# A change to a kernel

A Trainium2 kernel in raw Bass. Each change is traced through the code before it is run; then its result is given, and at the end why.

## The inputs

From the reference program:

~~~python
kernel_name = 'mk_adaln_ffn_d2_seqx_r4_fa6ca3'
~~~

The reference program's inputs, by name, type and shape:

~~~text
x: float32 [4, 512, 512]
cond_2048: float32 [4, 512]
L0_cond_W_ih: float32 [512, 1536]
L0_cond_W_hh: float32 [512, 1536]
L0_cond_b_ih: float32 [1536]
L0_cond_b_hh: float32 [1536]
L0_ffn_weight: float32 [512, 512]
L0_ffn_lora_A: float32 [8, 16, 512]
L0_ffn_lora_B: float32 [8, 512, 16]
L0_ffn_router_w: float32 [8, 512]
L1_ffn_gate_w: float32 [8, 512]
L1_ffn_gate_b: float32 [8]
L1_ffn_w1: float32 [8, 1024, 512]
L1_ffn_b1: float32 [8, 1024]
L1_ffn_w2: float32 [8, 512, 512]
L1_ffn_b2: float32 [8, 512]
~~~

## The kernel

This version passes the check below. Parts that the changes do not touch are left out, as marked.

~~~python
import numpy as np
import concourse.bass as bass
from concourse import mybir
from contextlib import ExitStack
F32 = mybir.dt.float32
F16 = mybir.dt.float16
I32 = mybir.dt.int32
U32 = mybir.dt.uint32
ACT = mybir.ActivationFunctionType
ALU = mybir.AluOpType
B, T, D = 4, 512, 512
P = 128
K = D // P
TB = 64
NB = T // TB
N = B * TB
G3 = 3 * K
E = 8
RANK = 16
HALF = (K * 2 * D + K * D) // 2
HEAD = 12
ITERS = 4
STEPS = (TB - HEAD) // ITERS
CHUNK = 768
CONV = 2 * 2 * HALF // CHUNK
GIB = G3 * N
SPAN = 8
LAP = 2 * SPAN
LAPS = TB // LAP
assert LAPS * 4 == 2 * E and LAPS == B and 2 * LAPS == NB
TT = N // P
LORA_SCALE = 32.0 / RANK
AS, WS = 16.0, 64.0
PS = AS * WS
YS = AS / (PS * PS)
LEAD = 8
FREE = LEAD - 1
ORDER = [("up", 0), ("up", 1), ("down", 0), ("up", 2), ("down", 1), ("up", 3), ("down", 2),
         ("up", 4), ("down", 3), ("up", 5), ("down", 4), ("up", 6), ("down", 5), ("up", 7),
         ("down", 6), ("down", 7)]
EARLY = 3
BASE_CUT = (0, 0, 20, 36, 48)
PARTS = ((0, 0), (1, 0), (0, 1))
UP = [(half, k, w, a) for half in range(2) for k in range(K) for w, a in PARTS]
DOWN = [(h, w, a) for h in range(K) for w, a in PARTS]
LOW = [(t, k, w, a) for t in range(TT) for k in range(K) for w, a in PARTS]
GI = [(k, w, a) for k in range(K) for w, a in PARTS]
BASE = [(o, k, w, a) for o in range(K) for k in range(K) for w, a in PARTS]
SIZE = {"up": len(UP), "down": len(DOWN), "gi": len(GI)}
def pieces(order, slots):
    flat = [(kind, i, j) for kind, i in order for j in range(SIZE[kind])]
    return [flat[s * len(flat) // slots:(s + 1) * len(flat) // slots] for s in range(slots)]
def ended(slots, kind):
    return [[i for k, i, j in slot if k == kind and j == SIZE[kind] - 1] for slot in slots]
def adaln_ffn_kernel(nc, x, h0, grid, w_ih, w_hh, b_ih, b_hh, w_base, lora_a, lora_b, w_router,
                     w_gate, b_gate, w_moe, b1, b2, ident, sel_all, iota_e, iota_f, out):
    scratch = nc.dram_tensor("moe_split", (2 * E, P, 2, HALF), F16).ap()
    gates_in = nc.dram_tensor("gates_in", (NB, P, GIB), F32).ap()
    ctx = ExitStack()
    with ctx:
        def sb(name, shape, dt):
            return ctx.enter_context(nc.sbuf_tensor(name, shape, dt))
        def pb(name):
            return ctx.enter_context(nc.psum_tensor(name, [P, 512], F32))
        def sem(name):
            return ctx.enter_context(nc.semaphore(name))
        whh = sb("whh", [P, 2, K, 3 * D], F16)
        wih = sb("wih", [P, 2, K, 3 * D], F16)
        wm = sb("wm", [P, 2, 2, 2, HALF], F16)
        wbase = sb("wbase", [P, 2, K, D], F16)
        wla = sb("wla", [P, 2, K, P], F16)
        wlb = sb("wlb", [P, 2, D], F16)
        gm = sb("gm", [P, 2, B, K, D], F16)
        wr = sb("wr", [P, K, E], F32)
        wg = sb("wg", [P, K, E], F32)
        bg16 = sb("bg16", [P, E], F32)
        idt = sb("idt", [P, P], F32)
        sela = sb("sela", [E, E, P], F16)
        iote = sb("iote", [P, E], F32)
        iotf = sb("iotf", [P, 2 * K], F32)
        bi = sb("bi", [P, G3], F32)
# ... lines 82 to 85 left out
        b2s = sb("b2s", [E, 2, D], F16)
        gi = sb("gi", [P, 2 * GIB + TB], F32)
        xr = sb("xr", [P, K, N], F32)
        hf = sb("hf", [P, K, B, TB], F32)
        hx = sb("hx", [P, K, N], F32)
        hxs = sb("hxs", [P, 2, K, N], F16)
        x1 = sb("x1", [P, K, N], F32)
        x1s = sb("x1s", [P, 2, K, N], F16)
        xs = (hxs, x1s)
        wb = sb("wb", [P, 2, N], F32)
        stage_l0 = sb("stage_l0", [P, K * D], F32)
        stage_grid = sb("stage_grid", [P, 3 * D], F32)
        axw = sb("axw", [P, TT, E, RANK], F32)
        axs = sb("axs", [P, 2, N], F16)
        glu = sb("glu", [P, 2, N], F32)
        lin = sb("lin", [P, 2, N], F32)
# ... lines 102 to 120 left out
        tw = sb("tw", [P, 3, TT, E], F32)
        wt = sb("wt", [E, 2, N], F16)
        hf_cols = hf[:, :, :, :].rearrange("p k b t -> p k (b t)")
        sela32 = hf[0:E].rearrange("p k b t -> p (k b t)").rearrange("p (e n) -> p e n", n=P)
        b2f = hx[0:E, 0:2, :].rearrange("p k n -> p (k n)")
        wm32 = [wm[:, i].rearrange("p a b n -> p (a b n)").bitcast(F32) for i in range(2)]
        st_la = glu[:, :, :].rearrange("p k n -> p (k n)")
# ... lines 128 to 137 left out
        bank_acc = [pb(f"bank_acc{i}") for i in range(2)]
# ... lines 139 to 143 left out
        p_wb = bank_wb[:, :].rearrange("p (e n) -> p e n", n=N)
# ... lines 145 to 156 left out
        S = {n: sem(n) for n in names}
# ... lines 158 to 165 left out
        TOP_CHAIN = 2 + 4 * TT
        GRU_CHAIN = 9
        GRID_CHAIN = 11 + 7 * K
        PAIR = pieces(ORDER, STEPS)
        UPS = ended(PAIR, "up")
        GIS = pieces([("gi", m) for m in range(G3)], SPAN)
        GI_ENDS = ended(GIS, "gi")
        def part_of(w, q):
            return w.rearrange("p (k n) -> p k n", k=K)[:, :, q * D:(q + 1) * D]
        def apart(engine):
            engine.sem_inc(passed[engine.engine], 1)
        @block.sync
        def _(sp):
# ... lines 179 to 192 left out
            def at(i):
                return bass.ds(i, 1) if not isinstance(i, int) else slice(i, i + 1)
            def load_x(v):
                sp.wait_ge(S["x_split"], v)
                sp.dma_start(xr[:, :, :], x[at(v * (NB - 1) % NB)]).then_inc(S["x_in"], 16)
            def load_half(n, par):
                sp.dma_start(wm32[0][:, par * HALF:(par + 1) * HALF], w_moe[at(n)]).then_inc(stage_in[par], 16)
# ... lines 200 to 206 left out
            for dst, src in ((stage_l0[:, :], w_base), (st_la, lora_a), (st_lb, lora_b)):
                sp.dma_start(dst, src).then_inc(S["l0_in"], 16)
            def lap(it, more):
                for q in range(4):
                    v = it * 2 + (1 + q // 2)
                    if more and q % 2 == 0:
                        load_x(v + 2)
                    if more and q == 1:
                        sp.wait_ge(S["grid_chain"], it * GRID_CHAIN + 2)
                        sp.dma_start(g_in, grid[at(it + 1)].to_broadcast([P, D])).then_inc(S["grid_in"], 16)
                    n = it * 4 + q
                    sp.wait_ge(S["moe_lo"], (it * 4 + (q + 1)) * (HALF // CHUNK))
                    sp.dma_start(scratch[at(n)], wm[:, 1, q % 2]).then_inc(stored[q % 2], 16)
                    if more or q < 2:
                        load_half(it * 4 + (q + 2), q % 2)
                    if more:
                        sp.wait_ge(S["gi_done"], v * G3 + (q % 2 + 1) * (G3 // 2))
                        sl = slice((q % 2) * GIB // 2, (q % 2 + 1) * GIB // 2)
                        sp.dma_start(gates_in[at(v * (NB - 1) % NB), :, sl],
                                     gi[:, GIB + sl.start:GIB + sl.stop]).then_inc(gi_stored[q % 2], 16)
# ... lines 227 to 229 left out
            for par in range(2):
                sp.wait_ge(stored[par], 16 * E + 16)
                sp.wait_ge(gi_stored[par], 16 * (NB - 2) + 16)
            experts = scratch.rearrange("(e h) p l n -> e p h (l n)", h=2)
            def ffn_block(f, gi_next, x_next):
                if gi_next:
                    sp.wait_ge(S["h_ready"], f * TB + (TB + 1))
                    sp.dma_start(gi[:, bass.ds(f % 2 * GIB, GIB)],
                                 gates_in[at(f + 2)]).then_inc(S["gi_in"], 16)
                with sp.Fori(0, ITERS) as it:
                    for e in range(2):
                        sp.wait_ge(S["down_mm"], f * 32 + it * 8 + K * (e + 1))
                        sp.dma_start(wm[:, e].rearrange("p h l n -> p h (l n)"),
                                     experts[bass.ds(it * 2 + e, 1)]).then_inc(w_in[e], 16)
                if x_next:
                    sp.wait_ge(S["x1_done"], f * 2 + 2)
# ... lines 246 to 251 left out
            ffn_block(NB - 1, False, False)
            sp.wait_ge(S["out_stored"], 16 * NB + 16)
        @block.tensor
        def _(pe):
            mm = nc.tensor.matmul
            def gru(t, early=None):
                pe.wait_ge(S["h_ready"], t + 1)
                for g in (0, 2, 1):
                    if g == 1 and early:
                        early()
                    for j in range(K):
                        col = (g * K + j) * P
                        for k in range(K):
                            for w in range(2):
                                last = mm(pg[g][:, j], whh[:, w, k, col:col + P], hs[:, k],
                                          start=(k == 0 and w == 0), stop=(k == K - 1 and w == 1))
                    last.then_inc(S["gates_mm"], 1)
            def gi_piece(v, par, m, j):
                k, w, a = GI[j]
                if j == 0 and not (isinstance(v, int) and v * G3 + m < len(gi_bank)):
                    pe.wait_ge(S["gi_done"], v * G3 + (m + 1 - len(gi_bank)))
                i = mm(gi_bank[m % len(gi_bank)][:, 0:N], wih[:, w, k, m * P:(m + 1) * P],
                       xs[par][:, a, k],
                       start=(j == 0), stop=(j == len(GI) - 1))
                if j == len(GI) - 1:
                    i.then_inc(S["gi_mm"], 1)
            def up_piece(f, it, i, j):
                half, k, w, a = UP[j]
                e, tile = i // K, i % K
                if j == 0:
                    if tile == 0:
                        pe.wait_ge(w_in[e], (f * ITERS + it + 1) * 16)
                    if i == 0:
                        pe.wait_ge(S["sample_lo"], f + 2)
                    pe.wait_ge(S["act_done"], f * 32 + it * 8 + (i + FREE))
                at = k * 2 * D + half * D + tile * P
                r = mm(bank_up[i % 2][:, half * N:(half + 1) * N],
                       wm[:, e, at // HALF, w, at % HALF:at % HALF + P], hxs[:, a, k],
                       start=(k == 0 and w == 0 and a == 0), stop=(k == K - 1 and a == 1))
                if j == len(UP) - 1:
                    r.then_inc(S["up_mm"], 1)
            def down_piece(f, it, i, j):
                hh, w, a = DOWN[j]
                e, tile = i // K, i % K
                if j == 0:
                    pe.wait_ge(S["y_lo"], f * 32 + it * 8 + (i + 1 + LEAD))
                at = K * 2 * D + tile * D + hh * P
                r = mm(bank_acc[hh // 2][:, (hh % 2) * N:(hh % 2 + 1) * N],
                       wm[:, e, at // HALF, w, at % HALF:at % HALF + P], ys[:, i % 2, a],
                       start=False, stop=False, skip_group_check=True)
                if j == len(DOWN) - 1:
                    r.then_inc(S["down_mm"], 1)
            def base(f, first, last_):
                for o, k, w, a in BASE[first:last_]:
                    mm(bank_up[o // 2][:, (o % 2) * N:(o % 2 + 1) * N], wbase[:, w, k, o * P:(o + 1) * P], hxs[:, a, k],
                       start=(o % 2 == 0 and k == 0 and w == 0 and a == 0), stop=False, skip_group_check=True)
            def sample(first, last_):
                for l in range(first, last_):
                    for b in range(B):
                        dst = bank_acc[l // 2][:, (l % 2) * N + b * TB:(l % 2) * N + (b + 1) * TB]
                        for k in range(K):
                            for w, a in PARTS:
                                i = mm(dst, gm[:, w, b, k, l * P:(l + 1) * P], x1s[:, a, k, b * TB:(b + 1) * TB],
                                       start=(k == 0 and w == 0 and a == 0), stop=(k == K - 1 and a == 1))
                i.then_inc(S["sample_mm"], 1)
            def logits(w):
                for tt in range(TT):
                    for k in range(K):
                        i = mm(p_log[:, tt], hx[:, k, tt * P:(tt + 1) * P], w[:, k], start=(k == 0), stop=(k == K - 1))
                i.then_inc(S["router_mm"], 1)
            def head(s, f):
                if s == 0:
                    pe.wait_ge(S["h_hi"], f + 1)
                    pe.wait_ge(S["hx_copied"], f + 1)
                    logits(wr)
                if s == 1:
                    pe.wait_ge(S["h_lo"], f + 1)
                    for tt, k, w, a in LOW:
                        i = mm(bank_acc[0][:, tt * P:(tt + 1) * P], hxs[:, a, k, tt * P:(tt + 1) * P], wla[:, w, k],
                               start=(k == 0 and w == 0 and a == 0), stop=(k == K - 1 and a == 1))
                    i.then_inc(S["ax_mm"], 1)
                if s in (1, 2, 3, 4):
                    base(f, BASE_CUT[s - 1], BASE_CUT[s])
                if s == 3:
                    pe.wait_ge(S["axw_done"], f + 1)
                    for tt in range(TT):
                        i = mm(bank_acc[1][:, tt * P:(tt + 1) * P], axw[:, tt].rearrange("p e r -> p (e r)"), idt[:, :],
                               start=True, stop=True)
                    i.then_inc(S["axt_mm"], 1)
                if s == 4:
                    pe.wait_ge(S["ax_lo"], f + 1)
                    for o in range(K):
                        for w, a in PARTS:
                            i = mm(bank_up[o // 2][:, (o % 2) * N:(o % 2 + 1) * N], wlb[:, w, o * P:(o + 1) * P], axs[:, a],
                                   start=False, stop=(a == 1), skip_group_check=True)
                    i.then_inc(S["l0_mm"], 1)
                if s == 6:
                    pe.wait_ge(S["x1_lo"], f + 1)
                    sample(0, 2)
                if s == 7:
                    sample(2, 4)
                if s == 8:
                    pe.wait_ge(S["sample_done"], f * 2 + 2)
                    logits(wg)
                if s == 10:
                    pe.wait_ge(S["dense_w"], f * 2 + 2)
                    for tt in range(TT):
                        i = mm(p_wt[:, tt * P:(tt + 1) * P], tw[:, 2, tt], idt[:, :], start=True, stop=True)
                    i.then_inc(S["wt_mm"], 1)
                if s == 11:
                    pe.wait_ge(S["wt_lo"], f + 1)
                    for hh in range(K):
                        for w, a in PARTS:
                            mm(bank_acc[hh // 2][:, (hh % 2) * N:(hh % 2 + 1) * N], b2s[:, w, hh * P:(hh + 1) * P], wt[:, a],
                               start=(hh % 2 == 0 and w == 0 and a == 0), stop=False, skip_group_check=True)
            def weights_over_partitions(f, it):
                pe.wait_ge(S["wb_done"], f * ITERS + it + 1)
                for e in range(2):
                    for a in range(2):
                        i = mm(p_wb[:, e], sela[:, bass.ds(it * 2 + e, 1)], wt[:, a], start=(a == 0), stop=(a == 1))
                i.then_inc(S["wb_mm"], 1)
            def lap(it, visits):
                for s in range(LAP):
                    c = s // SPAN
                    gru(it * LAP + s)
                    if c < visits:
                        if s % SPAN == 0:
                            pe.wait_ge(S["x_split"], it * 2 + (2 + c))
                        for _, m, j in GIS[s % SPAN]:
                            gi_piece(it * 2 + (1 + c), (1 + c) % 2, m, j)
            def blk(g, gru_on):
                f = g - 1
                for s in range(HEAD):
                    if gru_on:
                        gru(g * TB + s)
                    head(s, f)
                with pe.Fori(0, ITERS) as it:
                    def pieces_of(some):
                        for kind, i, j in some:
                            (up_piece if kind == "up" else down_piece)(f, it, i, j)
                    for s in range(STEPS):
                        if gru_on:
                            gru(g * TB + it * STEPS + (HEAD + s), lambda: pieces_of(PAIR[s][:EARLY]))
                        else:
                            pieces_of(PAIR[s][:EARLY])
                        if s == 0:
                            weights_over_partitions(f, it)
                        pieces_of(PAIR[s][EARLY:])
            pe.wait_ge(S["x_split"], 1)
            for m in range(G3):
                if m % K == 0:
                    pe.wait_ge(S["wih_split"], m // K + 1)
                for j in range(len(GI)):
                    gi_piece(0, 0, m, j)
            pe.wait_ge(S["whh_split"], 3)
            with pe.Fori(0, LAPS - 1) as it:
                lap(it, 2)
            lap(LAPS - 1, 1)
            pe.wait_ge(S["const_in"], 16 * 6)
            pe.wait_ge(S["l0_split"], 3)
            pe.wait_ge(S["grid_chain"], LAPS * GRID_CHAIN + 1)
            with pe.Fori(1, NB) as g:
                blk(g, True)
            blk(NB, False)
        @block.scalar
        def _(act):
            def run(dst, src, func, **kw):
                return nc.scalar.activation(dst, src, func, **kw)
            def gru_r(t):
                act.wait_ge(S["r_pre"], t + 1)
                run(rg[:, :, :], pre[:, 0], ACT.Sigmoid, scale=1 / PS).then_inc(S["r_done"], 1)
            def gru_nz(t):
                act.wait_ge(S["n_pre"], t + 1)
                run(ng[:, :, :], na[:, :, :], ACT.Tanh, scale=1 / PS).then_inc(S["n_done"], 1)
                act.wait_ge(S["z_pre"], t + 1)
                run(zg[:, :, :], pre[:, 1], ACT.Sigmoid, scale=1 / PS).then_inc(S["z_done"], 1)
            def gi_out(v, m, half):
                act.wait_ge(S["gi_mm"], v * G3 + (m + 1))
                if half and m % (G3 // 2) == 0:
                    act.wait_ge(gi_stored[m // (G3 // 2)], v * 16)
                run(gi[:, half * GIB + m * N:half * GIB + (m + 1) * N], gi_bank[m % len(gi_bank)][:, 0:N],
                    ACT.Identity, bias=bi[:, m:m + 1]).then_inc(S["gi_done"], 1)
            def x_hi(v, par):
                act.wait_ge(S["x_in"], v * 16 + 16)
                if not (isinstance(v, int) and v < 2):
                    act.wait_ge(S["gi_mm"], v * G3 - G3)
                run(xs[par][:, 0], xr[:, :, :], ACT.Copy, scale=AS).then_inc(S["x_hi"], 1)
            def head_start(f):
                act.wait_ge(S["h_kept"], f * TB + (TB + 1))
                act.wait_ge(S["sample_lo"], f + 1)
                run(hx[:, 0:K // 2, :], hf_cols[:, 0:K // 2], ACT.Copy)
                act.wait_ge(S["down_mm"], f * 32 + LEAD)
                run(hxs[:, 0], hf_cols, ACT.Copy).then_inc(S["h_hi"], 1)
            def head_mid(s, f):
                if s == 5:
                    act.wait_ge(S["x1_done"], f * 2 + 2)
                    run(x1s[:, 0], x1[:, :, :], ACT.Copy, scale=AS).then_inc(S["x1_hi"], 1)
                if s == 9:
                    run(hxs[:, 0], hx[:, :, :], ACT.Copy).then_inc(S["sample_hi"], 1)
            def head_end(s, f):
                if s in (1, 8):
                    which = int(s == 8)
                    act.wait_ge(S["top_diff"], f * 2 + which + 1)
                    run(tpr[:, :, :], tdf[:, :, :], ACT.Sigmoid, scale=1 / AS).then_inc(S["top_prob"], 1)
                if s == 3:
                    act.wait_ge(S["axt_mm"], f + 1)
                    run(axs[:, 0], bank_acc[1][:, 0:N], ACT.Copy, scale=LORA_SCALE / WS).then_inc(S["ax_hi"], 1)
                if s in (6, 7):
                    q = s - 6
                    act.wait_ge(S["sample_mm"], f * 2 + (q + 1))
                    run(hx[:, 2 * q:2 * q + 2, :].rearrange("p k n -> p (k n)"), bank_acc[q][:, :], ACT.Copy,
                        scale=1 / WS).then_inc(S["sample_done"], 1)
                if s == 10:
                    act.wait_ge(S["wt_mm"], f + 1)
                    run(wt[:, 0], p_wt, ACT.Copy, scale=AS).then_inc(S["wt_hi"], 1)
            def tile_mid(f, it, i):
                act.wait_ge(S["y_done"], f * 32 + it * 8 + (i + 1 + LEAD))
                act.wait_ge(S["down_mm"], f * 32 + it * 8 + (i + FREE))
                run(ys[:, i % 2, 0], lin[:, i % 2], ACT.Copy).then_inc(S["y_hi"], 1)
            def tile_end(f, it, i):
                act.wait_ge(S["up_mm"], f * 32 + it * 8 + (i + 1))
                act.wait_ge(S["y_done"], f * 32 + it * 8 + (i + FREE))
                run(glu[:, i % 2], bank_up[i % 2][:, 0:N], ACT.Sigmoid, scale=1.702 / PS,
                    bias=b1sig[:, bass.ds(it * 2 + i // K, 1), i % K]).then_inc(S["sig_done"], 1)
            def l0_hi(q):
                act.wait_ge(S["l0_in"], 48)
                dst, src = ((wbase[:, 0].rearrange("p k n -> p (k n)"), stage_l0[:, :]),
                            (wla[:, 0].rearrange("p k n -> p (k n)"), st_la), (wlb[:, 0], st_lb))[q]
                run(dst, src, ACT.Copy, scale=WS).then_inc(S["l0_hi"], 1)
            def lap(it, visits):
                for s in range(LAP):
                    gru_r(it * LAP + s)
                    gru_nz(it * LAP + s)
                    for c in range(CONV):
                        if c * LAP // CONV == s:
                            moe_hi(it, c)
                    c, at = s // SPAN, s % SPAN
                    if c < visits:
                        for m in (GI_ENDS[at - 1] if at else []) + (GI_ENDS[at] if at == SPAN - 1 else []):
                            gi_out(it * 2 + (1 + c), m, 1)
                    if visits == 2 and at == 1:
                        x_hi(it * 2 + (2 + c), c % 2)
                    if visits == 1 and s in (9, 10, 11):
                        l0_hi(s - 9)
            def blk(g, gru_on):
                f = g - 1
                head_start(f)
                for s in range(HEAD):
                    if gru_on:
                        gru_r(g * TB + s)
                    head_mid(s, f)
                    if gru_on:
                        gru_nz(g * TB + s)
                    head_end(s, f)
                with act.Fori(0, ITERS) as it:
                    for s in range(STEPS):
                        t = g * TB + it * STEPS + (HEAD + s)
                        if gru_on:
                            gru_r(t)
                        if s:
                            for i in UPS[s - 1]:
                                tile_mid(f, it, i)
                        if gru_on:
                            gru_nz(t)
                        for i in UPS[s]:
                            tile_end(f, it, i)
                    assert not UPS[STEPS - 1]
            def moe_hi(it, c):
                per = HALF // CHUNK
                q = c // per
                if c % per == 0:
                    act.wait_ge(stage_in[q % 2], (it * 2 + (q // 2 + 1)) * 16)
                    act.wait_ge(stored[q % 2], (it * 2 + (q // 2 + 1)) * 16)
                at = (c % per) * CHUNK
                run(wm[:, 1, q % 2, 0, at:at + CHUNK], wm32[0][:, (q % 2) * HALF + at:(q % 2) * HALF + at + CHUNK],
                    ACT.Copy, scale=WS).then_inc(S["moe_hi"], 1)
            for q in range(3):
                act.wait_ge(wih_in[q], 16)
                run(part_of(wih[:, 0].rearrange("p k n -> p (k n)"), q), part_of(wm32[0], q), ACT.Copy,
                    scale=WS).then_inc(S["wih_hi"], 1)
                if q == 0:
                    x_hi(0, 0)
            act.wait_ge(S["setup_dve"], 2)
            for q in range(3):
                act.wait_ge(whh_in[q], 16)
                run(part_of(whh[:, 0].rearrange("p k n -> p (k n)"), q), part_of(wm32[1], q), ACT.Copy,
                    scale=WS).then_inc(S["whh_hi"], 1)
                for m in range(q * K, (q + 1) * K):
                    gi_out(0, m, 0)
                if q == 0:
                    act.wait_ge(S["bias_in"], 16 * 6)
                    run(b2s[:, 0], b2f, ACT.Copy, scale=WS).then_inc(S["b2_hi"], 1)
            x_hi(1, 1)
            act.wait_ge(S["const_in"], 16 * 6)
            run(sela[:, :, :], sela32[:, :, :], ACT.Copy).then_inc(S["sel_ready"], 1)
            with act.Fori(0, LAPS - 1) as it:
                lap(it, 2)
            lap(LAPS - 1, 1)
            act.wait_ge(S["grid_chain"], LAPS * GRID_CHAIN + 1)
            with act.Fori(1, NB) as g:
                blk(g, True)
            blk(NB, False)
        @block.vector
        def _(dve):
            V = nc.vector
            tt_, ts_, stt_ = V.tensor_tensor, V.tensor_scalar, V.scalar_tensor_tensor
            def gru(t, base):
                n = [0]
                def link(i, *also):
                    n[0] += 1
                    i.then_inc(S["gru_chain"], 1)
                    for name in also:
                        dve.wait_ge(S[name], t + 1)
                    dve.wait_ge(S["gru_chain"], t * GRU_CHAIN + n[0])
                window = gi[:, bass.ds(base, GIB)].rearrange("p (m b t) -> p m b t", b=B, t=TB)
                def gates(g):
                    return now[:, g * K:(g + 1) * K]
                link(V.tensor_copy(now[:, :, :], window[:, :, :, 0:1]))
                dve.wait_ge(S["gates_mm"], t * 3 + 1)
                link(tt_(part[:, 0], pg[0][:, :, 0], gates(0), ALU.add))
                tt_(pre[:, 0], pg[0][:, :, 1], part[:, 0], ALU.add).then_inc(S["r_pre"], 1)
                dve.wait_ge(S["h_kept"], t + 1)
                dve.wait_ge(S["gates_mm"], t * 3 + 2)
                link(tt_(part[:, 2], pg[2][:, :, 0], bn[:, :, :], ALU.add))
                link(tt_(pre[:, 2], pg[2][:, :, 1], part[:, 2], ALU.add), "r_done")
                link(tt_(rn[:, :, :], pre[:, 2], rg[:, :, :], ALU.mult))
                tt_(na[:, :, :], rn[:, :, :], gates(2), ALU.add).then_inc(S["n_pre"], 1)
                dve.wait_ge(S["gates_mm"], t * 3 + 3)
                link(tt_(part[:, 1], pg[1][:, :, 0], gates(1), ALU.add))
                tt_(pre[:, 1], pg[1][:, :, 1], part[:, 1], ALU.add).then_inc(S["z_pre"], 1)
                dve.wait_ge(S["n_done"], t + 1)
                link(stt_(dh[:, :, :], ng[:, :, :], -AS, h[:, :, :], ALU.mult, ALU.add), "z_done")
                link(tt_(zd[:, :, :], dh[:, :, :], zg[:, :, :], ALU.mult))
                stt_(hs[:, :, 0], ng[:, :, :], AS, zd[:, :, :], ALU.mult, ALU.add)
                link(stt_(h[:, :, :], ng[:, :, :], AS, zd[:, :, :], ALU.mult, ALU.add))
                tt_(hs[:, :, 1], h[:, :, :], hs[:, :, 0], ALU.subtract).then_inc(S["h_ready"], 1)
                assert n[0] == GRU_CHAIN, n
            def x_lo(v, par):
                dve.wait_ge(S["x_hi"], v + 1)
                stt_(xs[par][:, 1], xr[:, :, :], AS, xs[par][:, 0], ALU.mult, ALU.subtract).then_inc(S["x_split"], 1)
            def top_a(which, f):
                base = (f * 2 + which) * TOP_CHAIN
                dve.wait_ge(S["router_mm"], f * 2 + which + 1)
                if which:
                    tt_(lg[:, :, :], p_log, bg16[:, :].unsqueeze(1).to_broadcast([P, TT, E]), ALU.add
                        ).then_inc(S["top_chain"], 1)
                else:
                    V.tensor_copy(lg[:, :, :], p_log).then_inc(S["top_chain"], 1)
                dve.wait_ge(S["top_chain"], base + 1)
                apart(dve)
                for tt in range(TT):
                    V.max(top[:, tt], lg[:, tt]).then_inc(S["top_chain"], 1)
                dve.wait_ge(S["top_chain"], base + (1 + TT))
                apart(dve)
                for tt in range(TT):
                    V.max_index(tix[:, tt], top[:, tt], lg[:, tt]).then_inc(S["top_chain"], 1)
                tt_(tdf[:, :, 0:1], top[:, :, 0:1], top[:, :, 1:2], ALU.subtract)
                tt_(tdf[:, :, 1:2], top[:, :, 1:2], top[:, :, 0:1], ALU.subtract).then_inc(S["top_diff"], 1)
                dve.wait_ge(S["top_chain"], base + (1 + 2 * TT))
                V.tensor_copy(tif[:, :, :], tix[:, :, 0:2]).then_inc(S["top_chain"], 1)
            def top_b(which, f):
                base = (f * 2 + which) * TOP_CHAIN
                dve.wait_ge(S["top_chain"], base + (2 + 2 * TT))
                dve.wait_ge(S["top_prob"], f * 2 + which + 1)
                for tt in range(TT):
                    for c in range(2):
                        ts_(tw[:, c, tt], iote[:, :], tif[:, tt, c:c + 1], tpr[:, tt, c:c + 1], ALU.is_equal, ALU.mult
                            ).then_inc(S["top_chain"], 1)
                dve.wait_ge(S["top_chain"], base + TOP_CHAIN)
                tt_(tw[:, 2], tw[:, 0], tw[:, 1], ALU.add).then_inc(S["dense_w"], 1)
                if not which:
                    dve.wait_ge(S["dense_w"], f * 2 + 1)
                    dve.wait_ge(S["ax_mm"], f + 1)
                    tt_(axw[:, :, :, :], p_ax, tw[:, 2].unsqueeze(3).to_broadcast([P, TT, E, RANK]),
                        ALU.mult).then_inc(S["axw_done"], 1)
            def head(s, f):
                if s == 0:
                    dve.wait_ge(S["h_hi"], f + 1)
                    tt_(hxs[:, 1], hf_cols, hxs[:, 0], ALU.subtract).then_inc(S["h_lo"], 1)
                if s in (1, 8):
                    top_a(int(s == 8), f)
                if s in (2, 9):
                    top_b(int(s == 9), f)
                if s == 3:
                    dve.wait_ge(S["ax_hi"], f + 1)
                    stt_(axs[:, 1], bank_acc[1][:, 0:N], LORA_SCALE / WS, axs[:, 0], ALU.mult, ALU.subtract).then_inc(S["ax_lo"], 1)
                if s == 4:
                    dve.wait_ge(S["l0_mm"], f + 1)
                    dve.wait_ge(S["x_in"], f * 16 + (NB + 1) * 16)
                    dve.wait_ge(S["out_stored"], f * 16 + 16)
                    for q in range(2):
                        sl = slice(2 * q, 2 * q + 2)
                        stt_(x1[:, sl, :].rearrange("p k n -> p (k n)"), bank_up[q][:, :], 1 / PS,
                             xr[:, sl, :].rearrange("p k n -> p (k n)"), ALU.mult, ALU.add).then_inc(S["x1_done"], 1)
                if s == 5:
                    dve.wait_ge(S["x1_hi"], f + 1)
                    stt_(x1s[:, 1], x1[:, :, :], AS, x1s[:, 0], ALU.mult, ALU.subtract).then_inc(S["x1_lo"], 1)
                if s == 10:
                    dve.wait_ge(S["wt_hi"], f + 1)
                    stt_(wt[:, 1], p_wt, AS, wt[:, 0], ALU.mult, ALU.subtract).then_inc(S["wt_lo"], 1)
                    dve.wait_ge(S["sample_hi"], f + 1)
                    tt_(hxs[:, 1], hx[:, :, :], hxs[:, 0], ALU.subtract).then_inc(S["sample_lo"], 1)
            def tile(f, it, i):
                e = it * 2 + i // K
                if i == 0:
                    dve.wait_ge(S["wb_done"], f * ITERS + it + 2)
                dve.wait_ge(S["up_mm"], f * 32 + it * 8 + (i + 1))
                dve.wait_ge(S["y_lo"], f * 32 + it * 8 + (i + FREE))
                dve.wait_ge(S["sig_done"], f * 32 + it * 8 + (i + 1))
                stt_(lin[:, i % 2], bank_up[i % 2][:, N:2 * N], b1s[:, bass.ds(e, 1), 1, i % K],
                     wb[:, i // K], ALU.add, ALU.mult)
                stt_(glu[:, i % 2], bank_up[i % 2][:, 0:N], b1s[:, bass.ds(e, 1), 0, i % K],
                     glu[:, i % 2], ALU.add, ALU.mult).then_inc(S["act_done"], 1)
            def moe_lo(it, c):
                per = HALF // CHUNK
                q = c // per
                at = (c % per) * CHUNK
                dve.wait_ge(S["moe_hi"], it * CONV + (c + 1))
                stt_(wm[:, 1, q % 2, 1, at:at + CHUNK], wm32[0][:, (q % 2) * HALF + at:(q % 2) * HALF + at + CHUNK],
                     WS, wm[:, 1, q % 2, 0, at:at + CHUNK], ALU.mult, ALU.subtract).then_inc(S["moe_lo"], 1)
            def l0_lo(q):
                dve.wait_ge(S["l0_hi"], q + 1)
                dst, src, hi = ((wbase[:, 1].rearrange("p k n -> p (k n)"), stage_l0[:, :],
                                 wbase[:, 0].rearrange("p k n -> p (k n)")),
                                (wla[:, 1].rearrange("p k n -> p (k n)"), st_la, wla[:, 0].rearrange("p k n -> p (k n)")),
                                (wlb[:, 1], st_lb, wlb[:, 0]))[q]
                stt_(dst, src, WS, hi, ALU.mult, ALU.subtract).then_inc(S["l0_split"], 1)
            def lap(it, visits):
                for s in range(LAP):
                    gru(it * LAP + s, it * LAP + s)
                    if visits == 2 and s % SPAN == 2:
                        x_lo(it * 2 + (2 + s // SPAN), s // SPAN % 2)
                    if visits == 1 and s in (10, 11, 12):
                        l0_lo(s - 10)
                    for c in range(CONV):
                        if c * LAP // CONV == s:
                            moe_lo(it, c)
            def blk(g, gru_on):
                f = g - 1
                if gru_on:
                    dve.wait_ge(S["gi_in"], g * 16)
                for s in range(HEAD):
                    if gru_on:
                        gru(g * TB + s, g % 2 * GIB + s)
                    head(s, f)
                with dve.Fori(0, ITERS) as it:
                    for s in range(STEPS):
                        if gru_on:
                            gru(g * TB + it * STEPS + (HEAD + s), g % 2 * GIB + it * STEPS + (HEAD + s))
                        if s == 0:
                            dve.wait_ge(S["wb_mm"], f * ITERS + it + 1)
                            ts_(wb[:, :, :], p_wb, YS / AS, None, ALU.mult).then_inc(S["wb_done"], 1)
                        for i in UPS[s]:
                            tile(f, it, i)
                dve.wait_ge(S["down_mm"], f * 32 + (32 + LEAD))
                for q in range(2):
                    v = x1[:, 2 * q:2 * q + 2, :].rearrange("p k n -> p (k n)")
                    stt_(v, bank_acc[q][:, :], 1 / PS, v, ALU.mult, ALU.add).then_inc(S["final_done"], 1)
            n = [0]
            def step(i):
                n[0] += 1
                i.then_inc(S["setup_dve"], 1)
                dve.wait_ge(S["setup_dve"], n[0])
            dve.wait_ge(S["bias_in"], 16 * 6)
            step(tt_(bi[:, 0:2 * K], bi[:, 0:2 * K], bh[:, 0:2 * K], ALU.add))
            step(ts_(bi[:, :], bi[:, :], PS, None, ALU.mult))
            for q in range(3):
                dve.wait_ge(S["wih_hi"], q + 1)
                stt_(part_of(wih[:, 1].rearrange("p k n -> p (k n)"), q), part_of(wm32[0], q), WS,
                     part_of(wih[:, 0].rearrange("p k n -> p (k n)"), q), ALU.mult, ALU.subtract
                     ).then_inc(S["wih_split"], 1)
                if q == 0:
                    x_lo(0, 0)
            step(ts_(bn[:, :, :], bh[:, 2 * K:3 * K].unsqueeze(2).to_broadcast([P, K, B]), PS, None, ALU.mult))
            step(ts_(b1sig[:, :, :], b1s[:, :, 0], 1.702, None, ALU.mult))
            step(ts_(b1s[:, :, 1], b1s[:, :, 1], 1.0, None, ALU.add))
            step(ts_(b1s[:, :, :, :], b1s[:, :, :, :], PS, None, ALU.mult))
            step(ts_(bg16[:, :], bg16[:, :], AS, None, ALU.mult))
            step(ts_(h[:, :, :], h[:, :, :], AS, None, ALU.mult))
            step(V.tensor_copy(hs[:, :, 0], h[:, :, :]))
            tt_(hs[:, :, 1], h[:, :, :], hs[:, :, 0], ALU.subtract).then_inc(S["h_ready"], 1)
            for q in range(3):
                dve.wait_ge(S["whh_hi"], q + 1)
                stt_(part_of(whh[:, 1].rearrange("p k n -> p (k n)"), q), part_of(wm32[1], q), WS,
                     part_of(whh[:, 0].rearrange("p k n -> p (k n)"), q), ALU.mult, ALU.subtract
                     ).then_inc(S["whh_split"], 1)
            x_lo(1, 1)
            dve.wait_ge(S["b2_hi"], 1)
            stt_(b2s[:, 1], b2f, WS, b2s[:, 0], ALU.mult, ALU.subtract).then_inc(S["b2_split"], 1)
            dve.wait_ge(S["gi_done"], G3)
            with dve.Fori(0, LAPS - 1) as it:
                lap(it, 2)
            lap(LAPS - 1, 1)
            dve.wait_ge(S["gi_done"], NB * G3)
            dve.wait_ge(S["const_in"], 16 * 6)
            with dve.Fori(1, NB) as g:
                blk(g, True)
            blk(NB, False)
        @block.gpsimd
        def _(pool):
            Q = nc.gpsimd
            def keep(t, col):
                pool.wait_ge(S["h_ready"], t + 2)
                apart(pool)
                dst = hf[:, :, :, col:col + 1] if isinstance(col, int) else hf[:, :, :, bass.ds(col, 1)]
                Q.tensor_copy(dst, h[:, :, :]).then_inc(S["h_kept"], 1)
            def grid_op(j, it):
                b = it * GRID_CHAIN + 1
                if j == 0:
                    pool.wait_ge(S["grid_in"], it * 16 + 16)
                else:
                    pool.wait_ge(S["grid_chain"], b + j)
                apart(pool)
# ... lines 765 to 771 left out
                elif j == 3:
                    i = tt(g_w1, g_i0, g_t, ALU.subtract)
                elif j == 4:
                    i = ts(g_w1, g_w1, 0.0, None, ALU.is_gt)
                elif j == 5:
                    i = tt(g_i0, g_i0, g_w1, ALU.subtract)
                elif j == 6:
                    i = tt(g_w1, g_t, g_i0, ALU.subtract)
                elif j == 7:
                    i = ts(g_w0, g_w1, -WS, WS, ALU.mult, ALU.add)
                elif j == 8:
                    i = ts(g_w1, g_w1, WS, None, ALU.mult)
                elif j == 9:
                    i = ts(g_i1, g_i0, -1.0, float(D - 2), ALU.max, ALU.min)
# ... lines 786 to 805 left out
            def tile_y(f, it, i):
                pool.wait_ge(S["act_done"], f * 32 + it * 8 + (i + 1 + LEAD))
                Q.tensor_tensor(lin[:, i % 2], glu[:, i % 2], lin[:, i % 2], ALU.mult).then_inc(S["y_done"], 1)
                pool.wait_ge(S["y_hi"], f * 32 + it * 8 + (i + 1))
                Q.tensor_tensor(ys[:, i % 2, 1], lin[:, i % 2], ys[:, i % 2, 0], ALU.subtract).then_inc(S["y_lo"], 1)
            def lap(it):
                for s in range(LAP):
                    keep(it * LAP + s, it * LAP + s)
                    for j in range(GRID_CHAIN):
                        if j * LAP // GRID_CHAIN == s:
                            grid_op(j, it)
            def blk(g, gru_on):
                f = g - 1
                pool.wait_ge(S["h_kept"], f * TB + (TB + 1))
                pool.wait_ge(S["sample_lo"], f + 1)
                apart(pool)
                Q.tensor_copy(hx[:, K // 2:, :], hf_cols[:, K // 2:]).then_inc(S["hx_copied"], 1)
                if gru_on:
                    pool.wait_ge(S["hx_copied"], f + 1)
                    pool.wait_ge(S["h_lo"], f + 1)
                    apart(pool)
                for s in range(HEAD):
                    if gru_on:
                        keep(g * TB + s, s)
                with pool.Fori(0, ITERS) as it:
                    for s in range(STEPS):
                        if gru_on:
                            keep(g * TB + it * STEPS + (HEAD + s), it * STEPS + (HEAD + s))
                        for i in UPS[s]:
                            tile_y(f, it, i)
# ... lines 836 to 851 left out
def kernel(**inputs):
# ... lines 853 to 858 left out
    def rows(w):
        return w.reshape(-1, P, w.shape[-1]).transpose(1, 0, 2)
# ... lines 861 to 889 left out
    args = [nc.dram_tensor(f"in_{k}", v.shape, _mybir.dt.from_np(v.dtype), kind="ExternalInput").ap()
            for k, v in arrays.items()]
    out = nc.dram_tensor("out", (NB, P, K, N), F32, kind="ExternalOutput").ap()
# ... lines 893 to 897 left out
~~~

## The check

Each version is built for the chip and then run in the instruction-level simulator with its race detector on. The run must end, and the outputs must be finite and agree with the reference within bounds. A version can fail by a data race, a semaphore race, a deadlock, NaN or inf, wrong values, a read of memory that it has not written, or a refusal by the build. The simulator fills memory that was never written with NaN and refuses most reads of bytes that still belong to an earlier tile.

## Change 1, to the kernel above

~~~diff
--- before.py
+++ after.py
@@ -39,7 +39,7 @@
          ("up", 4), ("down", 3), ("up", 5), ("down", 4), ("up", 6), ("down", 5), ("up", 7),
          ("down", 6), ("down", 7)]
 EARLY = 3
-BASE_CUT = (0, 0, 20, 36, 48)
+BASE_CUT = (0, 0, 24, 40, 48)
 PARTS = ((0, 0), (1, 0), (0, 1))
 UP = [(half, k, w, a) for half in range(2) for k in range(K) for w, a in PARTS]
 DOWN = [(h, w, a) for h in range(K) for w, a in PARTS]
@@ -367,8 +367,10 @@
             def weights_over_partitions(f, it):
                 pe.wait_ge(S["wb_done"], f * ITERS + it + 1)
                 for e in range(2):
+                    n = it * 2 + e
+                    pick = sela[:, n] if isinstance(n, int) else sela[:, bass.ds(n, 1)]
                     for a in range(2):
-                        i = mm(p_wb[:, e], sela[:, bass.ds(it * 2 + e, 1)], wt[:, a], start=(a == 0), stop=(a == 1))
+                        i = mm(p_wb[:, e], pick, wt[:, a], start=(a == 0), stop=(a == 1))
                 i.then_inc(S["wb_mm"], 1)
             def lap(it, visits):
                 for s in range(LAP):
@@ -379,24 +381,46 @@
                             pe.wait_ge(S["x_split"], it * 2 + (2 + c))
                         for _, m, j in GIS[s % SPAN]:
                             gi_piece(it * 2 + (1 + c), (1 + c) % 2, m, j)
-            def blk(g, gru_on):
+            def blk(g):
                 f = g - 1
                 for s in range(HEAD):
-                    if gru_on:
-                        gru(g * TB + s)
+                    gru(g * TB + s)
                     head(s, f)
                 with pe.Fori(0, ITERS) as it:
                     def pieces_of(some):
                         for kind, i, j in some:
                             (up_piece if kind == "up" else down_piece)(f, it, i, j)
                     for s in range(STEPS):
-                        if gru_on:
-                            gru(g * TB + it * STEPS + (HEAD + s), lambda: pieces_of(PAIR[s][:EARLY]))
-                        else:
-                            pieces_of(PAIR[s][:EARLY])
+                        gru(g * TB + it * STEPS + (HEAD + s), lambda: pieces_of(PAIR[s][:EARLY]))
                         if s == 0:
                             weights_over_partitions(f, it)
                         pieces_of(PAIR[s][EARLY:])
+            def last_blk(f):
+                def up(it, i):
+                    for j in range(SIZE["up"]):
+                        up_piece(f, it, i, j)
+                def down(it, i):
+                    for j in range(SIZE["down"]):
+                        down_piece(f, it, i, j)
+                def pair(it, more):
+                    for i in range(2, 2 * K):
+                        down(it, i - 2)
+                        up(it, i)
+                    down(it, 2 * K - 2)
+                    if more:
+                        weights_over_partitions(f, it + 1)
+                        up(it + 1, 0)
+                    down(it, 2 * K - 1)
+                    if more:
+                        up(it + 1, 1)
+                for s in range(HEAD):
+                    head(s, f)
+                    if s >= HEAD - 2:
+                        up(0, s - (HEAD - 2))
+                weights_over_partitions(f, 0)
+                with pe.Fori(0, ITERS - 1) as it:
+                    pair(it, True)
+                pair(ITERS - 1, False)
             pe.wait_ge(S["x_split"], 1)
             for m in range(G3):
                 if m % K == 0:
@@ -411,8 +435,8 @@
             pe.wait_ge(S["l0_split"], 3)
             pe.wait_ge(S["grid_chain"], LAPS * GRID_CHAIN + 1)
             with pe.Fori(1, NB) as g:
-                blk(g, True)
-            blk(NB, False)
+                blk(g)
+            last_blk(NB - 1)
         @block.scalar
         def _(act):
             def run(dst, src, func, **kw):
@@ -634,7 +658,8 @@
                     top_b(int(s == 9), f)
                 if s == 3:
                     dve.wait_ge(S["ax_hi"], f + 1)
-                    stt_(axs[:, 1], bank_acc[1][:, 0:N], LORA_SCALE / WS, axs[:, 0], ALU.mult, ALU.subtract).then_inc(S["ax_lo"], 1)
+                    stt_(axs[:, 1], bank_acc[1][:, 0:N], LORA_SCALE / WS, axs[:, 0], ALU.mult,
+                         ALU.subtract).then_inc(S["ax_lo"], 1)
                 if s == 4:
                     dve.wait_ge(S["l0_mm"], f + 1)
                     dve.wait_ge(S["x_in"], f * 16 + (NB + 1) * 16)
@@ -647,10 +672,10 @@
                     dve.wait_ge(S["x1_hi"], f + 1)
                     stt_(x1s[:, 1], x1[:, :, :], AS, x1s[:, 0], ALU.mult, ALU.subtract).then_inc(S["x1_lo"], 1)
                 if s == 10:
+                    dve.wait_ge(S["sample_hi"], f + 1)
+                    tt_(hxs[:, 1], hx[:, :, :], hxs[:, 0], ALU.subtract).then_inc(S["sample_lo"], 1)
                     dve.wait_ge(S["wt_hi"], f + 1)
                     stt_(wt[:, 1], p_wt, AS, wt[:, 0], ALU.mult, ALU.subtract).then_inc(S["wt_lo"], 1)
-                    dve.wait_ge(S["sample_hi"], f + 1)
-                    tt_(hxs[:, 1], hx[:, :, :], hxs[:, 0], ALU.subtract).then_inc(S["sample_lo"], 1)
             def tile(f, it, i):
                 e = it * 2 + i // K
                 if i == 0:
@@ -699,6 +724,7 @@
                         if gru_on:
                             gru(g * TB + it * STEPS + (HEAD + s), g % 2 * GIB + it * STEPS + (HEAD + s))
                         if s == 0:
+                            dve.wait_ge(S["act_done"], f * 32 + it * 8 + LEAD)
                             dve.wait_ge(S["wb_mm"], f * ITERS + it + 1)
                             ts_(wb[:, :, :], p_wb, YS / AS, None, ALU.mult).then_inc(S["wb_done"], 1)
                         for i in UPS[s]:
~~~

### Trace

1. The hunks in order.
   - `BASE_CUT` moves from 20/36 to 24/40. It touches bank_up and the base matmuls of head steps 2 to 4.
   - `weights_over_partitions` selects `sela[:, n]` when n is an int, else the old `bass.ds` form. It touches p_wb.
   - The tensor-engine `blk` loses `gru_on`, and `last_blk` is new. It touches bank_up, bank_acc, p_wb, and waits on act_done, y_lo, w_in, sample_lo, wb_done.
   - The calls become `blk(g)` and `last_blk(NB - 1)`.
   - A vector line at s == 3 is only wrapped.
   - In vector `head` s == 10, the sample_lo subtraction now precedes the wt_lo one.
   - Vector `blk` gains `dve.wait_ge(S["act_done"], f * 32 + it * 8 + LEAD)` before the wb evacuation.

2. BASE_CUT. BASE has 4·4·3 = 48 entries, 12 per o. The slices are now s=1: 0..0, s=2: 0..24 (o = 0 and 1, all of bank_up[0]), s=3: 24..40 (o=2, four of o=3), s=4: 40..48. All 48 are issued once and in the same order. Starts fall only at o=0 and o=2, one per bank, and the wlb matmuls follow with `start=False`. By the PSUM page of the Trainium skill a first matmul clears the bits of its whole bank, so one start per bank is the right count; columns of o=1 find clear bits and overwrite. The first write still comes at s=2. No change in dependences.

3. `pick`. For n = 0, 1 (`it` = 0 as an int) `sela[:, 0]` is [8, 128], stationary, with wt[:, a] of [8, 256] moving, into p_wb[:, e] of [128, 256]. Inside the hardware loop `it + 1` is an expression, so the old form is used: n = 2,3 / 4,5 / 6,7. All eight experts are covered and in range.

4. Counts in `last_blk`, f = 7. Before the loop: up(0,0) at s=10, up(0,1) at s=11, weights for 0. Loop trips 0, 1, 2 each issue up(it, 2..7), down(it, 0..7), weights it+1, up(it+1, 0..1). `pair(3, False)` issues up(3, 2..7) and down(3, 0..7). Totals: 32 ups, 32 downs, 4 weights, each in increasing index. up_mm, down_mm and wb_mm therefore reach what scalar, vector and sync expect, including `f * 32 + (32 + LEAD)`.

5. Does up(0,0), now ahead of head(11), read something unready? It waits w_in[0] ≥ 29·16, `S["sample_lo"], f + 2` and act_done ≥ 231. hxs hi is written by scalar at s == 9 (sample_hi), and hxs lo by vector after `sample_hi`, so sample_lo covers both. bank_up[0] was last read by the x1 `stt_`; the tensor engine passed sample_done, which follows x1_lo, x1_hi, and scalar's x1_done wait. The bank is free. For up(0,1), bank_up[1] is covered by the same chain.

6. Could that early up block the producers it needs? sample_lo sits before the `wt_hi` wait on vector, and sample_hi before `wt_mm` on scalar. Neither needs head(11). On sync, `ffn_block(NB - 1, False, False)` loads for it=0 once down_mm ≥ 7·32 + 4, already satisfied by block 6. The unprinted tail of the preceding ffn_block cannot be checked; what is printed there waits on block 6 events (`x1_done`). No cycle is visible.

7. One location is unprinted: p_wt (and p_log) are defined in the left-out lines after bank_wb. Were p_wt in bank_up[0], up(0,0) could meet its evacuation. If it shares bank_wb, W(0) comes after head(11), whose `wt_lo` wait covers vector's read, and scalar's read precedes that through wt_hi. The printed lines show no overlap with bank_up, so nothing is charged here.

8. The vector swap at s == 10. Within the blocks, earlier readers of hxs lo are LOW, base and the old ups; l0_mm was waited for at s == 4. The consumers of wt lo wait on wt_lo itself, in head(11). Did anyone use sample_lo as proof of wt_lo? Scalar's head_start and pool's copy use it for hx, which the subtraction reads; that still holds. In `blk` the ups still follow head(11).

9. Steady state of `pair`, trip it=0. down(0,0) waits y_lo ≥ 224+9: tile 0 through scalar's y_hi and pool. up(0,2) waits act_done ≥ 224+9: tile 0 evacuated from bank_up[0]. The pattern continues to down(0,5), up(0,7), down(0,6). Then W(1) waits `wb_done` ≥ 28+2, which is the evacuation for it=0 (initial count 1, as tile's own `it + 2` shows). p_wb is free. up(1,0) waits act_done ≥ 224+15, tile 6, and w_in[0] ≥ 30·16; sync loads wm[:,0] at down_mm ≥ 224+12, that is downs 0..3, the last users of that expert. down(0,7) still reads wm[:,1], which is reloaded only at downs 0..7. Weight buffers hold.

10. Is wb overwritten too early now that W(1) precedes down(0,7)? Vector's `ts_` for it=1 overwrites wb, which tile (0,7) reads. The new wait, act_done ≥ 224+8+8, is all eight tiles of it=0, all issued earlier on vector, so it cannot block. It orders the lin reads too, since each glu update carrying act_done follows its lin on a queue the PSUM page calls strict FIFO. At f=0, it=0 the wait needs 8; pool's tile 0 wait of `i + 1 + LEAD` = 9 implies the count begins at 8. Met.

11. Scalar order against the new order. 288 pieces over 13 slots put up ends in slots 1, 2, 3, 5, 7, 8, 10, 11. Scalar runs end0, mid0, end1, mid1, end2, mid2, end3, … mid6, end7, mid7. mid6 needs down 4, issued well before down 6; end7 needs up 7, issued before down 6, and y_done of tile 5; mid7 needs down 5. down(it,7) needs mid7, which precedes the next end0. up(it+1,0) needs only tile 6. Vector's next evacuation needs W(it+1), issued after down(it,6), whose y_lo follows mid6. No loop among tensor, scalar, vector, pool, sync.

12. Middle trip it=1 to 2 and last pair: up(3,0) waits w_in[0] ≥ 32·16, sync's last load at down_mm ≥ 224+28, downs 0..3 of it=2. `pair(3, False)` needs no further weights, and the final x1 update waits for down_mm 264. bank_acc gets its b2s start at s=11, with up(0,0) touching other banks; downs accumulate with `start=False`.

13. Weighing. No fault is found. The riskiest new access is the overwrite of wb after the early W(it+1), closed by the new act_done wait; next is up(0,0) into bank_up before head(11), closed by sample_lo with the sample_done chain. The residual risk is the unprinted place of p_wt. The forecast is that the version passes.

Verdict before the run: it passes the check (chance of passing: 88 in 100).

### Result

The version passed the check.

## Why change 1 passed

A near version failed with a data race:

~~~text
RaceCondition: Single-core race (core 0)
WRITE(wb) without proper synchronization with prior op READ(wb) which is DVE instruction #8038, but this WRITE is only synchronized with DVE instructions through #8037.
Prior Instruction I-13296 : DVE TensorScalarPtr out=[dt.float32@lin_set+256:[[512, 128], [1, 256]]] in=[dt.float32@bank_up1_set+256:[[512, 128], [1, 256]], dt.float32@b1s_set:R[DVE_tmp_13301][[64, 128], [8, 1]], dt.float32@wb_set+256:[[512, 128], [1, 256]]] op0=AluOpType.add reverse0=False op1=AluOpType.mult reverse1=False apply_transpose=False is_tensor_scalar_addr=False is_scalar_tensor_tensor=True is_tensor_tensor_scan=False negate_second_output=False 
[cut]
~~~

From that version to this one (the hunks that bear on the fault; 5 others are left out):

~~~diff
--- before.py
+++ after.py
@@ -722,4 +725,5 @@
                             gru(g * TB + it * STEPS + (HEAD + s), g % 2 * GIB + it * STEPS + (HEAD + s))
                         if s == 0:
+                            dve.wait_ge(S["act_done"], f * 32 + it * 8 + LEAD)
                             dve.wait_ge(S["wb_mm"], f * ITERS + it + 1)
                             ts_(wb[:, :, :], p_wb, YS / AS, None, ALU.mult).then_inc(S["wb_done"], 1)
~~~

The weakest place is the overwrite of `wb` by `ts_(wb[:, :, :], p_wb, YS / AS, None, ALU.mult)`. `tile` reads `wb[:, i // K]` into `lin` on the same vector engine, and the checker wants a semaphore path from that read to the write.

In `blk`, the path ran through the tensor engine. `down_piece` for tile 7 waits on `y_lo`, which follows that tile's `act_done`, and `weights_over_partitions` of the next trip is issued after it, so `wb_mm` covered every read. In `last_blk`, `weights_over_partitions(f, it + 1)` stands after `down(it, 2 * K - 2)` but before `down(it, 2 * K - 1)`, so `wb_mm` proves only tiles 0 to 6.

The near version had this order without the extra wait. Its message names a WRITE of `wb` against DVE #8038, synchronized only through #8037. The read uses `bank_up1_set+256`, `lin_set+256` and `wb_set+256`, which fits tile 7's `lin` instruction; #8037 is then likely tile 6's `glu` instruction. The write is likely this `ts_`.

The line `dve.wait_ge(S["act_done"], f * 32 + it * 8 + LEAD)` asks for 240 at f = 7, it = 1: all eight tiles of trip 0. The deciding rule is the message's.

On a chip. No chip run of this version is shown, and a pass in the simulator leaves that open.

The trace in hindsight. The forecast was right. Step 10 decided it: the overwrite of `wb` after the early `weights_over_partitions`, closed by the `act_done` wait.

Step 12 is false at "sync's last load at down_mm ≥ 224+28" and "`pair(3, False)` needs no further weights". The last load is that of `wm[:, 1]`, at 224+24+8 = 256, and `up(3, 4)` inside that call waits for `w_in[1]` ≥ 32·16. It cannot hang there: the load needs the downs through `down(2, 7)`, issued earlier.

Steps 6 and 7 left doubts on unprinted lines: the tail of `ffn_block` and the bank of `p_wt`. The pass settles both for the simulator.

To carry over. When matmuls whose semaphore gates a buffer's overwrite are moved ahead of the instruction that waited for that buffer's last reader, check whether another wait still covers that reader, even one on the overwriting engine itself.
